# A change to a kernel

A Trainium2 kernel in raw Bass. Each change is traced through the code before it is run; then its result is given, and at the end why.

## The inputs

The reference program's inputs, by name, type and shape:

~~~text
x: float32 [625, 768]
src: int32 [20625]
dst: int32 [20625]
L0_gnn_W: float32 [768, 768]
L0_gnn_b: float32 [768]
L0_ffn_norm1_w: float32 [768]
L0_ffn_norm3_w: float32 [768]
L0_ffn_gate_w: float32 [8, 768]
L0_ffn_w1: float32 [8, 1024, 768]
L0_ffn_b1: float32 [8, 1024]
L0_ffn_w2: float32 [8, 768, 1024]
L0_ffn_b2: float32 [8, 768]
L0_ffn_w3: float32 [8, 1024, 768]
L0_ffn_b3: float32 [8, 1024]
L0_ffn_fc1_w: float32 [2048, 768]
L0_ffn_fc1_b: float32 [2048]
L0_ffn_fc2_w: float32 [768, 2048]
L0_ffn_fc2_b: float32 [768]
L1_gnn_W_fc: float32 [64, 64]
L1_gnn_attn_l: float32 [12, 64]
L1_gnn_attn_r: float32 [12, 64]
L1_gnn_W_res: float32 [64, 64]
L1_ffn_norm_w: float32 [768]
L1_ffn_router_w: float32 [8, 768]
L1_ffn_gate_w: float32 [8, 1536, 768]
L1_ffn_up_w: float32 [8, 1536, 768]
L1_ffn_down_w: float32 [8, 768, 1536]
~~~

## The kernel

This version passes the check below. Parts that the changes do not touch are left out, as marked.

~~~python
# ... lines 1 to 6 stand in the diff
I32 = mybir.dt.int32
ALU = mybir.AluOpType
ACT = mybir.ActivationFunctionType
AX = mybir.AxisListType
T, D, H = 625, 768, 12
HD = D // H
EDGES = 20625
NE = 8
I0, IS, I1 = 1024, 2048, 1536
# ... lines 16 to 22 stand in the diff
GS = 214
NG = 3
RING = 4
WS = 64.0
NEG = -1e30
BANK = 512
C_ZERO, C_ALL = 2, 11
# ... lines 30 to 35 stand in the diff
        self.lead = 1 if gated else 0
        self.wide = D * (3 if gated else 2)
        self.cols = self.wide + (2 if bias else 0)
        self.raw = [sem(f"{name}_unit_loaded{r}") for r in range(RING)]
        self.hi = sem(f"{name}_unit_high")
        self.lo = sem(f"{name}_unit_low")
        self.up = sem(f"{name}_up_done")
# ... lines 43 to 56 left out
def bass_gnn_moe_stack(nc, x, src, dst, gnn_w, vecs, gate0, gate1, units0, units_s, units1,
                       bias_out, w_heads, attn_lr, out):
    ctx = ExitStack()
    with ctx:
        def sb(name, shape, dt=F32):
            return ctx.enter_context(nc.sbuf_tensor(name, shape, dt))
        def sem(name):
            return ctx.enter_context(nc.semaphore(name))
# ... lines 65 to 68 left out
        xres = sb("xres", [P, NT, D])
        z = sb("z", [P, NT, D])
        xf = sb("xf", [P, NT, D])
        big = sb("big", [128, 7500])
        ext = sb("ext", [128, 6500])
        cds = sb("cds", [P, NT, T])
        mask = sb("mask", [P, NT, T], BF16)
        raw01 = sb("raw01", [128, 2, 3 * D + 2])
        wh = sb("wh", [128, RING, 3 * D], F16)
        wl = sb("wl", [128, RING, 3 * D], F16)
        ident = sb("ident", [128, 128])
        ones = sb("ones", [128, 128])
        tri = sb("tri", [P, P])
        vec = sb("vec", [P, 2, D])
        gates = sb("gates", [128, 2, KC, NE])
# ... lines 84 to 89 stand in the diff
        dinv = sb("dinv", [P, NT])
        sm = sb("sm", [P, 16, NT, NE])
        s8 = sb("s8", [P, 8, NE])
        cst8 = sb("cst8", [P, 3, NT, NE])
        tabf = sb("tabf", [1, 3, NTAB, NE])
        tab1 = sb("tab1", [1, 4, NTAB + 1])
        tabi = sb("tabi", [1, 2, NTAB + 1], I32)
        slots_f = sb("slots_f", [P, 2, NT])
        slots_i = sb("slots_i", [P, 2, NT], I32)
        wts = sb("wts", [P, 2, NT])
        dot = sb("dot", [1, 1])
        cmb = sb("cmb", [P, NT, NE + 1])
        cmbT = sb("cmbT", [NE + 1, T])
        cols = sb("cols", [P, 12, NT])
        a12 = sb("a12", [P, 2, NT, H + 1])
        region = lambda t, a, n: t[:, a:a + n]
        tD = region(big, 0, KC * T).rearrange("p (c n) -> p c n", c=KC)
        CT = big[0:P, 3750:3750 + NT * T].rearrange("p (t n) -> p t n", t=NT)
        a1T = big[0:H, 3750:4375]
        a1m = big[0:H, 4375:5625].rearrange("p (s n) -> p s n", s=2)
        xrows = region(big, 0, 2 * D).rearrange("p (t d) -> p t d", t=2)
        yrows = region(big, 1536, 2 * D).rearrange("p (t d) -> p t d", t=2)
        xTh = region(big, 3072, 768).bitcast(F16).rearrange("p (c n) -> p c n", c=KC)
        xTl = region(big, 3840, 768).bitcast(F16).rearrange("p (c n) -> p c n", c=KC)
        sbuf = region(big, 4608, 512).rearrange("p (s n) -> p s n", s=2)
        tbuf = region(big, 5120, 512).rearrange("p (s n) -> p s n", s=2)
        hh = region(big, 5632, 256).bitcast(F16).rearrange("p (s n) -> p s n", s=2)
# ... lines 117 to 123 stand in the diff
        sides = region(big, 3840, 1875).bitcast(F16).rearrange("p (s q n) -> p s q n", s=3, q=2)
        outT = region(big, 5715, T)
        outn = big[0:P, 6340:6340 + NT * HD].rearrange("p (t e) -> p t e", t=NT)
        pT = ext[0:P, 0:6250].bitcast(F16).rearrange("p (s q k n) -> p s q k n", s=2, q=2, k=NT)
        ident16 = sb("ident16", [128, 128], F16)
# ... lines 129 to 134 stand in the diff
                 big[0:P, 0:NT * T].rearrange("p (s n) -> p s n", s=NT)]
        values = wh[0:P, :, :].rearrange("p a n -> p (a n)")[:, 0:NT * 2 * D]\
            .rearrange("p (t h e) -> p t h e", t=NT, h=H)
        wheads = wl32[:, 640:896]
        alr = ext[0:P, 0:2 * D].rearrange("p (a n) -> p a n", a=2)
        prod = ext[0:P, 1536:1536 + 2 * D].rearrange("p (a n) -> p a n", a=2)
# ... lines 141 to 147 stand in the diff
        def tiles5(two_banks, parts):
            return two_banks[0:parts, 0:NT * 128].rearrange("p (t n) -> p t n", t=NT)[:, :, 0:P]
        prob32 = prob
# ... lines 151 to 156 stand in the diff
        def side_bank(s, t=None):
            v = bank(2, 2).bitcast(F16)[:, s * NT * 128:(s + 1) * NT * 128].rearrange("p (t n) -> p t n", t=NT)
            return v[:, :, 0:P] if t is None else v[:, t, 0:P]
        def yT(ph):
            return region(big, 6152, KC * ph.n).rearrange("p (c n) -> p c n", c=KC)
        def y_bank(b, n, ph):
            return bank(b, n).rearrange("p (c n) -> p c n", c=2 * n)[:, :, 0:ph.n]
        s_const = sem("s_const")
        s_fence = sem("s_fence")
        s_x = sem("s_x")
        s_edge = sem("s_edge")
        s_wg = sem("s_wg")
        s_vec = [sem(f"s_vec{i}") for i in range(2)]
        s_small = sem("s_small")
        s_zero = sem("s_zero")
        s_v = sem("s_v")
        s_sq = sem("s_sq")
# ... lines 174 to 181 stand in the diff
        s_rowsok = sem("s_rowsok")
        s_tp = sem("s_tp")
        s_tpe = sem("s_tpe")
        s_hmm = sem("s_hmm")
        s_hev = sem("s_hev")
        s_agg = sem("s_agg")
# ... lines 188 to 266 left out
        def ffn_sync(sp, ph, n_pass, routed):
# ... lines 268 to 272 left out
            def load(i, e, u):
                g = i * ph.ic + u
                sp.wait_ge(ph.hi, g + 1)
                sp.wait_ge(ph.lo, g + 1)
                w = units[id(ph)]
                unit = w[bass.ds(e, 1), u, :, :].rearrange("a p n -> p (a n)") if routed else w[u, :, :]
                sp.dma_start(raw[u % RING][:, 0:ph.cols], unit).then_inc(ph.raw[u % RING], 16)
# ... lines 280 to 308 left out
        def ffn_scalar(act, ph, n_pass):
            half = ph.n // 2
            def high(i, u):
# ... lines 312 to 316 left out
                nc.scalar.activation(wh[:, u % RING, 0:ph.wide], raw[u % RING][:, 0:ph.wide], ACT.Copy,
                                     scale=WS).then_inc(ph.hi, 1)
            def x_high(i):
                for k in range(3):
                    act.wait_ge(ph.xt, i * 3 + k + 1)
                    src_ = bank(6 + k % 2).rearrange("p (c n) -> p c n", c=2)[:, :, 0:ph.n]
                    nc.scalar.activation(xTh[:, 2 * k:2 * k + 2, 0:ph.n], src_, ACT.Copy).then_inc(ph.xhi, 1)
            def rows_out(i, r):
                act.wait_ge(ph.yt, i * 3 + r + 1)
                act.wait_ge(ph.yfree, i + 1)
                nc.scalar.activation(yrows.rearrange("p t d -> p (t d)")[0:half, r * BANK:(r + 1) * BANK],
                                     bank(3)[0:half, :], ACT.Copy).then_inc(ph.yr, 1)
# ... lines 329 to 331 left out
            with act.Fori(0, n_pass) as i:
                for u in range(ph.ic):
# ... lines 334 to 336 left out
                    if ph.bias:
                        act.wait_ge(ph.hi, g + 1 + RING)
                        bias = bsm[:, u % RING, 0:1]
                    else:
                        bias = 0.0
                    a = bank(4 + u % 2)[:, 0:ph.n]
                    nc.scalar.activation(sbuf[:, u % 2, 0:ph.n], a, ACT.Silu, bias=bias,
                                         scale=1.0 / WS).then_inc(ph.silu, 1)
# ... lines 345 to 349 left out
                nc.scalar.activation(yT(ph)[:, 0:4, :], y_bank(0, 2, ph), ACT.Copy,
                                     scale=1.0 / WS).then_inc(ph.ya, 1)
            for r in range(3):
                rows_out(n_pass, r)
        def ffn_vector(dve, ph, n_pass):
            def low(i, u):
# ... lines 356 to 360 left out
                nc.vector.scalar_tensor_tensor(
                    out=wl[:, u % RING, 0:ph.wide], in0=raw[u % RING][:, 0:ph.wide], scalar=WS,
                    in1=wh[:, u % RING, 0:ph.wide], op0=ALU.mult, op1=ALU.subtract).then_inc(ph.lo, 1)
            def x_low(i):
                for k in range(3):
                    dve.wait_ge(ph.xhi, i * 3 + k + 1)
                    src_ = bank(6 + k % 2).rearrange("p (c n) -> p c n", c=2)[:, :, 0:ph.n]
                    nc.vector.tensor_tensor(xTl[:, 2 * k:2 * k + 2, 0:ph.n], src_,
                                            xTh[:, 2 * k:2 * k + 2, 0:ph.n], ALU.subtract).then_inc(ph.xlo, 1)
# ... lines 370 to 373 left out
            with dve.Fori(0, n_pass) as i:
                for u in range(ph.ic):
# ... lines 376 to 380 left out
                    if ph.gated:
                        gate = bank(4 + u % 2)[:, 256:256 + ph.n]
                        t_ = tbuf[:, u % 2, 0:ph.n]
                        if ph.bias:
                            dve.wait_ge(ph.lo, g + 1 + RING)
                            nc.vector.scalar_tensor_tensor(out=t_, in0=gate, scalar=bsm[:, u % RING, 1:2],
                                                           in1=s_, op0=ALU.add, op1=ALU.mult).then_inc(ph.hseq, 1)
                        else:
                            nc.vector.tensor_tensor(t_, gate, s_, ALU.mult).then_inc(ph.hseq, 1)
                        dve.wait_ge(ph.hseq, g * 2 + 1)
                        nc.vector.tensor_scalar(h_, t_, 1.0 / WS, None, ALU.mult).then_inc(ph.hseq, 1)
                        dve.wait_ge(ph.hseq, g * 2 + 2)
                        nc.vector.scalar_tensor_tensor(out=l_, in0=t_, scalar=1.0 / WS, in1=h_, op0=ALU.mult,
                                                       op1=ALU.subtract).then_inc(ph.h, 1)
                    else:
                        nc.vector.tensor_copy(h_, s_).then_inc(ph.hseq, 1)
                        dve.wait_ge(ph.hseq, g + 1)
                        nc.vector.tensor_tensor(l_, s_, h_, ALU.subtract).then_inc(ph.h, 1)
# ... lines 399 to 401 left out
                nc.vector.tensor_scalar(yT(ph)[:, 4:6, :], y_bank(2, 1, ph), 1.0 / WS, None,
                                        ALU.mult).then_inc(ph.yv, 1)
        def ffn_tensor(pe, ph, n_pass):
# ... lines 405 to 432 left out
            def down(i, u, first, last):
                g = i * ph.ic + u
                if first:
# ... lines 436 to 440 left out
                for c in range(KC):
                    o = ps[:, c * 256:c * 256 + ph.n]
                    w_ = slice(w0 + c * 128, w0 + (c + 1) * 128)
                    for k, (r_, l_) in enumerate(((hs, wh), (ls, wh), (hs, wl))):
                        ins = nc.tensor.matmul(o, l_[:, u % RING, w_], r_, start=first and k == 0 and c % 2 == 0,
                                               stop=last and k == 2, skip_group_check=True)
# ... lines 447 to 461 left out
            with pe.Fori(0, n_pass) as i:
# ... lines 463 to 474 left out
            for r in range(3):
                out_transposed(n_pass, r)
        def lagged(op, j, m, lag, first):
            if m >= lag:
                op(j, m - lag)
            elif not first:
# ... lines 481 to 489 stand in the diff
            sp.dma_start(gates[:, 0, :, :], gate0.rearrange("(c p) e -> p c e", p=128)).then_inc(s_small, 16)
            sp.dma_start(gates[:, 1, :, :], gate1.rearrange("(c p) e -> p c e", p=128)).then_inc(s_small, 16)
            sp.dma_start(bout[:, :], bias_out).then_inc(s_small, 16)
            sp.wait_ge(s_const, C_ZERO)
            sp.dma_start(x_slots.rearrange("(t p) d -> p t d", p=B // 2),
                         raw01[0:B // 2, 0:1, 0:D].to_broadcast([B // 2, 2 * NTAB + 2, D])).then_inc(s_zero, 16)
            sp.dma_start(x_shared.rearrange("(t p) d -> p t d", p=GS // 2),
                         raw01[0:GS // 2, 0:1, 0:D].to_broadcast([GS // 2, 2 * NG + 2, D])).then_inc(s_zero, 16)
            sp.dma_start(y_slots[(NE + 1) * B:(NPMAX + 1) * B, :].rearrange("(t p) d -> p t d", p=B // 2),
                         raw01[0:B // 2, 0:1, 0:D].to_broadcast([B // 2, 2 * (NPMAX - NE), D])).then_inc(s_zero, 16)
            sp.wait_ge(s_zero, 48)
            sp.wait_ge(s_fence, ENGINES * F_GRAPH)
            sp.dma_start(vec[:, 0, :], vecs[2, :].partition_broadcast(P)).then_inc(s_vec[0], 16)
            sp.wait_ge(s_fence, ENGINES * F_MHA)
            sp.dma_start(vec[:, 1, :], vecs[3, :].partition_broadcast(P)).then_inc(s_vec[1], 16)
            sp.wait_ge(s_rowsok, R_XF0)
            sp.dma_start(x_shared[0:T, :].rearrange("(t p) d -> p t d", p=P), xf[:, :, :]).then_inc(s_lx, 16)
            ffn_sync(sp, ph_s, NG, False)
            sp.wait_ge(s_fence, ENGINES * F_SHARED)
            sp.dma_start(xf[:, :, :], y_shared[GS:GS + T, :].rearrange("(t p) d -> p t d", p=P)).then_inc(s_ys, 16)
            ffn_sync(sp, ph_0, passes(sp), True)
            sp.wait_ge(s_wh, 1)
            for q in range(2):
                for m in range(2):
                    sp.dma_start(wheads[64 * q:64 * q + 64, 128 * m + 64 * q:128 * m + 64 * q + 64],
                                 w_heads[:, m, :]).then_inc(s_al, 16)
            for a in range(2):
                sp.dma_start(alr[:, a, :], attn_lr[a, :].partition_broadcast(P)).then_inc(s_al, 16)
            sp.wait_ge(s_fence, ENGINES * F_ROUTE1)
            ffn_sync(sp, ph_1, passes(sp), True)
            for t in range(NT):
                sp.wait_ge(s_add, NT + t + 1)
                sp.dma_start(out[t * P:(t + 1) * P, :], xres[:, t, :]).then_inc(s_done, 16)
            sp.wait_ge(s_done, 16 * NT)
        @block.gpsimd
        def _(pool):
# ... lines 526 to 531 left out
                pool.sem_inc(ph.yr, 1)
                pool.sem_inc(ph.yfree, 1)
            pool.sem_inc(s_pT, NT)
            for s_ in (s_exp, s_rm):
                pool.sem_inc(s_, 2)
            for s_ in (s_mTl, s_mfin, s_madd, s_gTl, s_gfin, s_gadd):
# ... lines 538 to 544 stand in the diff
            nc.gpsimd.memset(ones[:, :], 1.0).then_inc(s_const, 1)
            pool.wait_ge(s_const, 4)
            nc.gpsimd.affine_select(out=ident[:, :], in_=ident[:, :], compare_op=ALU.not_equal, fill=1.0, base=0,
                                    pattern=[[-1, 128]], channel_multiplier=1).then_inc(s_const, 1)
            nc.gpsimd.affine_select(out=tri[:, :], in_=ones[0:P, 0:P], compare_op=ALU.is_gt, fill=0.0, base=0,
                                    pattern=[[1, P]], channel_multiplier=-1).then_inc(s_const, 1)
            for k, (base, step) in enumerate(((0, 1), (B, B), ((NE - 1) * B, -B))):
                nc.gpsimd.iota(cst8[:, k, :, :], pattern=[[0, NT], [step, NE]], base=base, channel_multiplier=0,
                               allow_small_or_imprecise_dtypes=True).then_inc(s_const, 1)
            nc.gpsimd.iota(tabf[:, 0, :, :], pattern=[[1, NTAB], [0, NE]], base=-NE, channel_multiplier=0,
                           allow_small_or_imprecise_dtypes=True).then_inc(s_const, 1)
            nc.gpsimd.iota(tab1[:, 0, :], pattern=[[1, NTAB + 1]], base=0, channel_multiplier=0,
                           allow_small_or_imprecise_dtypes=True).then_inc(s_const, 1)
            def scatter(layer):
                pool.wait_ge(s_slot, layer + 1)
                pool.wait_ge(s_zero, 48)
                for k in range(2):
                    for t in range(NT):
                        pool.indirect_dma_start(
                            out=x_slots, out_offset=bass.IndirectOffsetOnAxis(ap=slots_i[:, k, t:t + 1], axis=0),
                            in_=xf[:, t, :], in_offset=None).then_inc(s_scat, 16)
                pool.wait_ge(s_scat, (layer + 1) * 16 * 2 * NT)
            def gather():
                for t in range(NT):
                    for k in range(2):
                        pool.indirect_dma_start(
                            out=rows[t][k], out_offset=None, in_=y_slots,
                            in_offset=bass.IndirectOffsetOnAxis(ap=slots_i[:, k, t:t + 1], axis=0)
                        ).then_inc(s_gat[t], 16)
            def join(layer):
                if layer == 0:
                    pool.wait_ge(s_ys, 16)
                    for t in range(NT):
                        nc.gpsimd.tensor_tensor(z[:, t, :], z[:, t, :], xf[:, t, :], ALU.add).then_inc(s_joined, 1)
                for t in range(NT):
                    pool.wait_ge(s_joined, t + 1 if layer == 0 else 2 * NT)
                    nc.gpsimd.tensor_tensor(xres[:, t, :], xres[:, t, :], z[:, t, :], ALU.add)\
                        .then_inc(s_joined, 1)
            fence(pool, F_GRAPH)
            with pool.Fori(0, H) as h:
                pool.wait_ge(s_mfin, h + 2)
                at = z[:, :, bass.ds(h * HD, HD)]
                nc.gpsimd.tensor_tensor(at, at, outn, ALU.add).then_inc(s_madd, 1)
# ... lines 588 to 597 left out
            def head_added(h):
                pool.wait_ge(s_gfin, h + 2)
                at = z[:, :, bass.ds(h * HD, HD)] if not isinstance(h, int) else z[:, :, h * HD:(h + 1) * HD]
                nc.gpsimd.tensor_tensor(at, at, outn, ALU.add).then_inc(s_gadd, 1)
            def gat_turn(j, first):
                for m in range(10):
                    q, t = divmod(m, 5)
                    pool.wait_ge(s_rm, j * 10 + m + 3)
                    nc.gpsimd.tensor_tensor(prob[:, m % 5, :], prob[:, m % 5, :], cds[:, m % 5, :],
                                            ALU.mult).then_inc(s_pc, 1)
                    if t == 2 and not first:
                        head_added(j * 2 + q - 2)
            gat_turn(0, True)
            with pool.Fori(1, H // 2) as j:
# ... lines 612 to 621 left out
        def _(act):
            count = {"sq": 0, "tpa": 0}
            def root():
                count["sq"] += 1
                act.wait_ge(s_var, count["sq"])
                nc.scalar.activation(rs[:, 1, :], rs[:, 0, :], ACT.Sqrt).then_inc(s_sq, 1)
            def squares():
                count["sq"] += 1
                act.wait_ge(s_var, count["sq"])
                for t in range(NT):
                    ins = nc.scalar.activation(xf[:, t, :], z[:, t, :], ACT.Square, accum_out=rs[:, 0, t:t + 1])
                ins.then_inc(s_sq, 1)
            def transposed_out():
                for c in range(1, KC, 2):
                    act.wait_ge(s_tp, KC * (count["tpa"] // 3) + c + 1)
# ... lines 637 to 652 stand in the diff
                                     tiles5(bank(4 + 2 * (i % 2), 2), P), ACT.Copy).then_inc(s_cda, 1)
            root()
            fence(act, F_GRAPH)
            root()
            squares()
            root()
            act.wait_ge(s_rowsok, R_XN0)
            for t in range(NT):
                nc.scalar.activation(vst[t][:, :, 0:2, :], heads_twice(t), ACT.Copy).then_inc(s_vh, 1)
            act.wait_ge(s_zero, 48)
            def sides_out(h, q):
                act.wait_ge(s_sides, h + 1)
                for s, scale in ((0, 0.5), (1, 0.25)):
                    ins = nc.scalar.activation(sides[:, s, q, :].rearrange("p (t n) -> p t n", t=NT),
                                               side_bank(s), ACT.Copy, scale=scale)
                ins.then_inc(s_sidea, 1)
            def exp(j, m):
                act.wait_ge(s_mx, j * 10 + m + 1)
                nc.scalar.activation(prob32[:, m % 2, :], score_bank(m), ACT.Exp,
                                     bias=cols[:, m // 5, m % 5:m % 5 + 1],
                                     accum_out=cols[:, 2 + m // 5, m % 5:m % 5 + 1]).then_inc(s_exp, 1)
            def high(j, m):
# ... lines 675 to 677 left out
                nc.scalar.activation(pT[:, 0, q, :, t * P:(t + 1) * P], tiles5(bank(4, 2), P), ACT.Copy)\
                    .then_inc(s_mTh, 1)
            def sum_out(j, m):
                act.wait_ge(s_mpv, j * 10 + 5 * (m // 5) + 10)
                nc.scalar.activation(outT, bank(6, 2)[:, 0:T], ACT.Copy).then_inc(s_mout, 1)
            def mha_turn(j, first, last):
                for m in range(10):
                    q, t = divmod(m, 5)
                    if t == NT - 1 and not (first and q == 0):
                        sum_out(j, m)
                    lagged(high, j, m, 1, first)
                    exp(j, m)
                    if t == 2 and not (last and q == 1):
# ... lines 691 to 693 left out
            with act.Fori(1, H // 2 - 1) as j:
# ... lines 695 to 722 left out
            for t in range(NT):
                nc.scalar.activation(values[:, t, :, 0:HD], xf[:, t, :].rearrange("p (h e) -> p h e", h=H),
                                     ACT.Copy).then_inc(s_gvh, 1)
            def branches(j, m):
# ... lines 727 to 732 left out
                nc.scalar.activation(prob[:, m % 5, :], terms[q][:, m % 5, :], ACT.Exp,
                                     bias=cols[:, 2 + q, m % 5:m % 5 + 1])
                nc.scalar.activation(slow[:, m % 2, :], terms[q][:, m % 5, :], ACT.Exp, scale=0.2,
                                     bias=cols[:, 4 + q, m % 5:m % 5 + 1]).then_inc(s_ge, 1)
# ... lines 737 to 746 left out
            def gat_sum_out(h):
                act.wait_ge(s_pv, h * 5 + 15)
                nc.scalar.activation(outT, bank(6, 2)[:, 0:T], ACT.Copy).then_inc(s_gout, 1)
# ... lines 750 to 776 left out
        def _(dve):
            count = {"v": 0, "sq": 0, "tp": 0, "route": 0}
            def step(ins):
                count["v"] += 1
                ins.then_inc(s_v, 1)
                dve.wait_ge(s_v, count["v"])
            def root_of(dst_):
                count["sq"] += 1
                dve.wait_ge(s_sq, count["sq"])
                step(nc.vector.reciprocal(dst_, rs[:, 1, :]))
                step(nc.vector.tensor_tensor(rs[:, 2, :], dst_, dst_, ALU.mult))
                step(nc.vector.tensor_tensor(rs[:, 2, :], rs[:, 2, :], rs[:, 0, :], ALU.mult))
                step(nc.vector.tensor_scalar(rs[:, 2, :], rs[:, 2, :], -0.5, 1.5, ALU.mult, ALU.add))
                step(nc.vector.tensor_tensor(dst_, dst_, rs[:, 2, :], ALU.mult))
            def layernorm():
                for t in range(NT):
                    for k in range(2):
                        ins = nc.vector.bn_stats(st[:, t, k, :], xres[:, t, k * D // 2:(k + 1) * D // 2])
                step(ins)
                for t in range(NT):
                    ins = nc.vector.bn_aggr(mv[:, t, :], st[:, t, :, :].rearrange("p a b -> p (a b)"))
                step(ins)
                nc.vector.tensor_scalar(rs[:, 0, :], mv[:, :, 1], 1e-5, None, ALU.add).then_inc(s_var, 1)
                root_of(rs[:, 3, :])
                for t in range(NT):
                    ins = nc.vector.tensor_scalar(z[:, t, :], xres[:, t, :], mv[:, t, 0:1], rs[:, 3, t:t + 1],
                                                  ALU.subtract, ALU.mult)
                step(ins)
            def rmsnorm(eps, v, n_vec):
                nc.vector.tensor_scalar(rs[:, 2, :], rs[:, 3, :], 1.0, None, ALU.mult).then_inc(s_var, 1)
                count["sq"] += 1
                dve.wait_ge(s_sq, count["sq"])
                nc.vector.tensor_scalar(rs[:, 0, :], rs[:, 0, :], 1.0 / D, eps, ALU.mult, ALU.add)\
                    .then_inc(s_var, 1)
                root_of(rs[:, 3, :])
                dve.wait_ge(s_vec[v], n_vec)
                for t in range(NT):
                    ins = nc.vector.scalar_tensor_tensor(out=xf[:, t, :], in0=z[:, t, :], scalar=rs[:, 3, t:t + 1],
                                                         in1=vec[:, v, :], op0=ALU.mult, op1=ALU.mult)
                ins.then_inc(s_rowsok, 1)
            def transposed_out():
                for c in range(0, KC, 2):
                    dve.wait_ge(s_tp, KC * (count["tp"] // 3) + c + 1)
# ... lines 820 to 855 stand in the diff
                ins = nc.vector.tensor_reduce(rs[:, 0, i:i + 1], cds[:, i, :], AX.X, ALU.add)
                ins.then_inc(s_cdv, 1)
            dve.wait_ge(s_cdv, NT)
            nc.vector.tensor_scalar(rs[:, 0, :], rs[:, 0, :], 1.0, None, ALU.add).then_inc(s_var, 1)
            root_of(dinv[:, :])
            dve.wait_ge(s_hev, NT)
            for t in range(NT):
                ins = nc.vector.tensor_scalar(xf[:, t, :], xf[:, t, :], dinv[:, t:t + 1], None, ALU.mult)
# ... lines 864 to 866 left out
            nc.vector.memset(dot[0:1, 0:1], 0.0).then_inc(s_rowsok, 1)
            for i in range(NT):
                dve.wait_ge(s_agg, i + 1)
                step(nc.vector.tensor_tensor(z[:, i, :], ps[0:P, (i % 2) * 1024:(i % 2) * 1024 + D], xf[:, i, :],
                                             ALU.add))
                nc.vector.scalar_tensor_tensor(out=xres[:, i, :], in0=z[:, i, :], scalar=dinv[:, i:i + 1],
                                               in1=xres[:, i, :], op0=ALU.mult, op1=ALU.add).then_inc(s_aggv, 1)
            dve.wait_ge(s_aggv, NT)
            fence(dve, F_GRAPH)
            layernorm()
            rmsnorm(1e-5, 1, 16)
            for t in range(NT):
                dve.wait_ge(s_vh, t + 1)
                nc.vector.tensor_tensor(vst[t][:, :, 2:4, :], heads_twice(t), vst[t][:, :, 0:2, :],
                                        ALU.subtract).then_inc(s_vl, 1)
            def side_out(h, q):
                dve.wait_ge(s_sidea, h + 1)
                nc.vector.tensor_scalar(sides[:, 2, q, :].rearrange("p (t n) -> p t n", t=NT), side_bank(2),
                                        0.25, None, ALU.mult).then_inc(s_sidev, 1)
# ... lines 886 to 889 left out
            def low(j, m):
                q, t = divmod(m, 5)
                dve.wait_ge(s_mTh, j * 10 + m + 1)
                nc.vector.tensor_tensor(pT[:, 1, q, :, t * P:(t + 1) * P], tiles5(bank(4, 2), P),
                                        pT[:, 0, q, :, t * P:(t + 1) * P], ALU.subtract).then_inc(s_mTl, 1)
# ... lines 895 to 925 left out
            def route(layer):
# ... lines 927 to 935 left out
                nc.vector.tensor_tensor(tmp, lg, bc(top), ALU.subtract).then_inc(s_lge, 1)
# ... lines 937 to 940 left out
                for k in range(2):
                    of = p if k == 0 else p2
# ... lines 943 to 951 left out
                nc.vector.tensor_tensor(sel, oh[0], oh[1], ALU.add).then_inc(s_rd, 1)
                if layer == 0:
# ... lines 954 to 957 left out
                    nc.vector.tensor_tensor(cmb[:, :, 0:NE], tmp, cand, ALU.add).then_inc(s_cm, 1)
# ... lines 959 to 965 left out
                at = 1
                for k, d in enumerate((1, 2, 4)):
                    step(nc.vector.tensor_copy(s8[:, 2 + k, :], s8[:, at, :]))
                    step(nc.vector.tensor_tensor(s8[:, 2 + k, d:NE], s8[:, at, d:NE], s8[:, at, 0:NE - d], ALU.add))
                    at = 2 + k
# ... lines 971 to 991 left out
            def combine(layer):
# ... lines 993 to 1002 left out
                for t in range(NT):
# ... lines 1004 to 1007 left out
                    nc.vector.scalar_tensor_tensor(out=xres[:, t, :], in0=rows[t][1],
                                                   scalar=wts[:, 1, t:t + 1], in1=xres[:, t, :],
                                                   op0=ALU.mult, op1=ALU.add).then_inc(s_add, 1)
            rmsnorm(1e-5, 0, 32)
            dve.wait_ge(s_rowsok, R_XF0)
# ... lines 1013 to 1025 left out
            nc.vector.memset(dot[0:1, 0:1], 0.0).then_inc(s_rowsok, 1)
# ... lines 1027 to 1040 left out
            for t in range(NT):
                dve.wait_ge(s_gvh, t + 1)
                nc.vector.tensor_tensor(values[:, t, :, HD:2 * HD], xf[:, t, :].rearrange("p (h e) -> p h e", h=H),
                                        values[:, t, :, 0:HD], ALU.subtract).then_inc(s_gvl, 1)
            def own_row(h, q):
                col = ident[0:H, bass.ds(h, 1)] if not isinstance(h, int) else ident[0:H, h:h + 1]
                nc.vector.tensor_scalar(a1m[:, q, :], a1T, col, None, ALU.mult).then_inc(s_am, 1)
# ... lines 1048 to 1051 left out
            def shifts(h, q):
# ... lines 1053 to 1055 left out
                nc.vector.tensor_tensor(cols[:, 8, :], cols[:, q, :], a2, ALU.add).then_inc(s_gseq, 1)
                dve.wait_ge(s_gseq, h * 3 + 1)
                nc.vector.scalar_tensor_tensor(out=cols[:, 9, :], in0=cols[:, 8, :], scalar=0.2, in1=cols[:, 8, :],
                                               op0=ALU.mult, op1=ALU.max).then_inc(s_gseq, 1)
                dve.wait_ge(s_gseq, h * 3 + 2)
                nc.vector.tensor_tensor(cols[:, 2 + q, :], a2, cols[:, 9, :], ALU.subtract).then_inc(s_gseq, 1)
                nc.vector.scalar_tensor_tensor(out=cols[:, 4 + q, :], in0=a2, scalar=0.2, in1=cols[:, 9, :],
                                               op0=ALU.mult, op1=ALU.subtract).then_inc(s_gb, 1)
# ... lines 1064 to 1073 left out
            def gat_low(j, m):
                q, t = divmod(m, 5)
                dve.wait_ge(s_gTh, j * 10 + m + 1)
                nc.vector.tensor_tensor(pT[:, 1, q, :, t * P:(t + 1) * P], tiles5(bank(4, 2), P),
                                        pT[:, 0, q, :, t * P:(t + 1) * P], ALU.subtract).then_inc(s_gTl, 1)
# ... lines 1079 to 1091 left out
            def gat_turn(j, first):
                for m in range(10):
# ... lines 1094 to 1100 left out
                    if t == 2 and not first:
                        gat_fin(h - 2, q)
                    lagged(gat_low, j, m, 3, first)
                    if t == 3 and not (first and q == 0):
# ... lines 1105 to 1108 left out
            with dve.Fori(1, H // 2) as j:
# ... lines 1110 to 1118 left out
            for t in range(NT):
                ins = nc.vector.scalar_tensor_tensor(out=xres[:, t, :], in0=z[:, t, :], scalar=0.0,
                                                     in1=xres[:, t, :], op0=ALU.max, op1=ALU.add)
            step(ins)
            layernorm()
            rmsnorm(1e-6, 1, 32)
            dve.wait_ge(s_rowsok, R_XF1)
# ... lines 1126 to 1132 left out
        def _(pe):
# ... lines 1134 to 1140 left out
                    o = bank(4 + 2 * (c % 2), 2)
                    for t in range(NT):
                        ins = nc.tensor.transpose(o[:, t * 128:t * 128 + P], rows_[:, t, c * 128:(c + 1) * 128],
                                                  ident[0:P, 0:P])
                    ins.then_inc(s_tp, 1)
                    count["tp"] += 1
# ... lines 1147 to 1157 stand in the diff
                for n0, n1 in ((0, BANK), (BANK, D)):
                    for c in range(KC):
                        ins = nc.tensor.matmul(ps[0:P, (t % 2) * 1024 + n0:(t % 2) * 1024 + n1],
# ... lines 1161 to 1186 stand in the diff
                o = bank(4 + 2 * (i % 2), 2)
                for k in range(NT):
                    ins = nc.tensor.transpose(o[0:P, k * 128:k * 128 + P], CT[:, k, i * P:(i + 1) * P],
                                              ident[0:P, 0:P])
                ins.then_inc(s_cT, 1)
            pe.wait_ge(s_rowsok, R_HS)
            for i in range(NT):
                if i >= 2:
                    pe.wait_ge(s_aggv, i - 1)
                for n0, n1 in ((0, BANK), (BANK, D)):
                    for k in range(NT):
                        ins = nc.tensor.matmul(ps[0:P, (i % 2) * 1024 + n0:(i % 2) * 1024 + n1],
                                               CT[:, k, i * P:(i + 1) * P], xf[:, k, n0:n1],
# ... lines 1200 to 1203 left out
            def parts(t, h, part):
                v = vst[t][:, bass.ds(h, 1), part:part + 2, :] if not isinstance(h, int) \
                    else vst[t][:, h:h + 1, part:part + 2, :]
                return v.rearrange("p a c e -> p (a c e)")
            def sides_transposed(h):
                for s, part in enumerate((1, 0, 2)):
# ... lines 1210 to 1212 left out
            def scores(j, m, last):
# ... lines 1214 to 1216 left out
                if t == 4 and not (last and q == 1):
# ... lines 1218 to 1220 left out
                for n0, n1 in ((0, BANK), (BANK, T)):
# ... lines 1222 to 1273 left out
            def route(layer, n_transposed, ok):
                pe.wait_ge(s_rowsok, ok)
# ... lines 1276 to 1311 left out
            pe.wait_ge(s_rowsok, R_Z1)
# ... lines 1313 to 1434 left out
~~~

## The check

Each version is built for the chip and then run in the instruction-level simulator with its race detector on. The run must end, and the outputs must be finite and agree with the reference within bounds. A version can fail by a data race, a semaphore race, a deadlock, NaN or inf, wrong values, a read of memory that it has not written, or a refusal by the build. The simulator fills memory that was never written with NaN and refuses most reads of bytes that still belong to an earlier tile.

## Change 1, to the kernel above

~~~diff
--- before.py
+++ after.py
@@ -1,6 +1,7 @@
 import concourse.bass as bass
 from concourse import mybir
 from contextlib import ExitStack
+import struct
 F32 = mybir.dt.float32
 F16 = mybir.dt.float16
 BF16 = mybir.dt.bfloat16
@@ -16,7 +17,12 @@
 P, NT = 125, 5
 KC = D // 128
 EC = EDGES // P
-EU = 3
+EU = 5
+GROUPS = ((0, 6), (6, 12), (12, 18), (18, 23), (23, 28), (28, 33))
+TP, TH, TQ = 628, 314, 157
+FIELD = 4096.0
+SHIFT = 66.0
+ROUND = 1.5 * 2.0 ** 35
 B = 176
 NPMAX = NE + (2 * T - NE) // B
 NTAB = NPMAX + 1
@@ -30,6 +36,8 @@
 F_GRAPH, F_MHA, F_ROUTE0, F_SHARED, F_EXP0, F_LAYER0, F_GAT, F_ROUTE1, F_EXP1 = range(1, 10)
 R_Z0, R_HS, R_XN0, R_XF0, R_Z1, R_XF1 = range(1, 7)
 N_RD = 1
+def f16_pair(v):
+    return struct.unpack("<f", struct.pack("<ee", v, v))[0]
 class Phase:
     def __init__(self, sem, name, ic, gated, bias, n, rows):
         self.ic, self.gated, self.bias, self.n, self.rows = ic, gated, bias, n, rows
@@ -84,6 +92,8 @@
         bout = sb("bout", [NE + 1, D])
         edges_i = sb("edges_i", [P, 2, EC], I32)
         edges_f = sb("edges_f", [P, 2, EC])
+        field = edges_i[:, 0, :].bitcast(F32)
+        upper = edges_i[:, 1, :].bitcast(F32)
         st = sb("st", [P, NT, 2, 6])
         mv = sb("mv", [P, NT, 2])
         rs = sb("rs", [P, 4, NT])
@@ -117,7 +127,6 @@
         hl = region(big, 5888, 256).bitcast(F16).rearrange("p (s n) -> p s n", s=2)
         bsm = region(big, 6144, 8).rearrange("p (s n) -> p s n", s=RING)
         wg = region(ext, 0, KC * D).rearrange("p (c n) -> p c n", c=KC)
-        hot = ext[0:P, 4608:4608 + 1875].bitcast(F16).rearrange("p (s a n) -> p s a n", s=EU, a=2)
         vst = [(wh if t < 3 else wl)[0:P, :, :].rearrange("p a n -> p (a n)")
                [:, (t % 3) * H * 256:(t % 3 + 1) * H * 256].rearrange("p (h c e) -> p h c e", h=H, c=4)
                for t in range(NT)]
@@ -129,6 +138,12 @@
         both = sb("both", [128, HD])
         raw32 = raw01[0:P, :, :].rearrange("p a n -> p (a n)")
         wl32 = wl[:, :, :].rearrange("p a n -> p (a n)").bitcast(F32)
+        wh32 = wh[:, :, :].rearrange("p a n -> p (a n)").bitcast(F32)
+        hot = wl32[:, 0:EU * (TP + TH) // 2].bitcast(F16).rearrange("p (s n) -> p s n", s=EU)
+        hot2 = wl32[:, 0:EU * (TP + TH) // 2].rearrange("p (s n) -> p s n", s=EU)
+        low_v = wl32[0:P, 2400:2400 + NT * TH].rearrange("p (t n) -> p t n", t=NT)
+        high_r = wh32[0:P, 0:NT * TH].rearrange("p (t n) -> p t n", t=NT)
+        high_v = wh32[0:P, 1600:1600 + NT * TH].rearrange("p (t n) -> p t n", t=NT)
         prob = raw32[:, 0:NT * T].rearrange("p (s n) -> p s n", s=NT)
         slow = raw32[:, NT * T:(NT + 2) * T].rearrange("p (s n) -> p s n", s=2)
         terms = [wl32[0:P, 0:NT * T].rearrange("p (s n) -> p s n", s=NT),
@@ -141,7 +156,7 @@
         rows = [[(big if t < 4 else ext)[0:P, (t % 4 * 2 + k) * D:(t % 4 * 2 + k + 1) * D] for k in range(2)]
                 for t in range(NT)]
         raw = [raw01[:, 0, :], raw01[:, 1, :], region(ext, 0, 3 * D + 2), region(ext, 2400, 3 * D + 2)]
-        iota16 = sb("iota16", [P, T], F16)
+        iota16 = sb("iota16", [P, TP], F16)
         ps = ctx.enter_context(nc.psum_tensor("ps", [128, 8 * BANK], F32))
         def bank(b, n=1):
             return ps[:, b * BANK:(b + n) * BANK]
@@ -151,6 +166,10 @@
         def heads_twice(t):
             v = xf[:, t, :].rearrange("p (h e) -> p h e", h=H)
             return v.unsqueeze(2).to_broadcast([P, H, 2, HD])
+        def count_banks(g):
+            at = (g + 1) % 2 * 4
+            b = bank(at, 4)[0:P, :].rearrange("p (t n) -> p t n", t=4)
+            return b[:, :, 0:TH], b[:, 0:2, TH:TH + TQ]
         def score_bank(m, n0=0, n1=T):
             at = (0, 1, 0, 0, 1)[m % 5] * 1024
             return ps[0:P, at + n0:at + n1]
@@ -174,8 +193,8 @@
         s_var = sem("s_var")
         s_hot = sem("s_hot")
         s_cmm = sem("s_cmm")
-        s_ct = sem("s_ct")
-        s_ctv = sem("s_ctv")
+        s_high = sem("s_high")
+        s_unp = sem("s_unp")
         s_cT = sem("s_cT")
         s_cda = sem("s_cda")
         s_cdv = sem("s_cdv")
@@ -481,9 +500,13 @@
                 op(j - 1, m - lag + 10)
         @block.sync
         def _(sp):
-            sp.dma_start(xres[:, :, :], x.rearrange("(t p) d -> p t d", p=P)).then_inc(s_x, 16)
-            sp.dma_start(edges_i[:, 0, :], src.rearrange("(p c) -> p c", p=P)).then_inc(s_edge, 16)
-            sp.dma_start(edges_i[:, 1, :], dst.rearrange("(p c) -> p c", p=P)).then_inc(s_edge, 16)
+            for a, ends in enumerate((src, dst)):
+                rows_e = ends.rearrange("(p c) -> p c", p=P)
+                for p0, p1 in ((0, 112), (112, P)):
+                    sp.dma_start(edges_i[p0:p1, a, :], rows_e[p0:p1, :]).then_inc(s_edge, 16)
+            rows_x = x.rearrange("(t p) d -> p t d", p=P)
+            for p0, p1 in ((0, 112), (112, P)):
+                sp.dma_start(xres[p0:p1, :, :], rows_x[p0:p1, :, :]).then_inc(s_x, 16)
             sp.dma_start(wg[:, :, :], gnn_w.rearrange("(c p) n -> p c n", p=128)).then_inc(s_wg, 16)
             for v in range(2):
                 sp.dma_start(vec[:, v, :], vecs[v, :].partition_broadcast(P)).then_inc(s_vec[v], 16)
@@ -538,7 +561,7 @@
                 pool.sem_inc(s_, 1)
             for s_ in (s_mpv, s_pv):
                 pool.sem_inc(s_, 2 * NT)
-            nc.gpsimd.iota(iota16[:, :], pattern=[[1, T]], base=0, channel_multiplier=0,
+            nc.gpsimd.iota(iota16[:, :], pattern=[[1, TP]], base=0, channel_multiplier=0,
                            allow_small_or_imprecise_dtypes=True).then_inc(s_const, 1)
             nc.gpsimd.memset(raw01[:, 0, 0:D], 0.0).then_inc(s_const, 1)
             nc.gpsimd.memset(ident[:, :], 0.0).then_inc(s_const, 1)
@@ -637,16 +660,26 @@
                     nc.scalar.activation(tD[:, c, :].rearrange("p (t n) -> p t n", t=NT),
                                          tiles5(bank(6, 2), 128), ACT.Copy).then_inc(s_tpa, 1)
                     count["tpa"] += 1
+            def upper_counts(g):
+                act.wait_ge(s_cmm, GROUPS[g][1] * EU)
+                if g:
+                    act.wait_ge(s_unp, 3 * g)
+                main, tail = count_banks(g)
+                nc.scalar.activation(high_r[:, 0:4, :], main, ACT.Copy, bias=ROUND).then_inc(s_high, 1)
+                nc.scalar.activation(high_r[:, 4, :].rearrange("p (a n) -> p a n", a=2), tail, ACT.Copy,
+                                     bias=ROUND).then_inc(s_high, 1)
+                act.wait_ge(s_high, 3 * g + 2)
+                nc.scalar.activation(high_v[:, :, :], high_r[:, :, :], ACT.Copy, scale=1.0 / FIELD,
+                                     bias=-ROUND / FIELD).then_inc(s_high, 1)
+            upper_counts(0)
             root()
+            for g in range(1, len(GROUPS)):
+                upper_counts(g)
             transposed_out()
             for t in range(NT):
                 act.wait_ge(s_hmm, t + 1)
                 nc.scalar.activation(xf[:, t, :], ps[0:P, (t % 2) * 1024:(t % 2) * 1024 + D], ACT.Copy)\
                     .then_inc(s_hev, 1)
-            act.wait_ge(s_cmm, EC)
-            for i in range(NT):
-                nc.scalar.activation(CT[:, i, 0:4 * P], ps[0:P, i * BANK:i * BANK + 4 * P], ACT.Copy)\
-                    .then_inc(s_ct, 1)
             for i in range(NT):
                 act.wait_ge(s_cT, i + 1)
                 nc.scalar.activation(cds[:, i, :].rearrange("p (k n) -> p k n", k=NT),
@@ -820,36 +853,95 @@
                     nc.vector.tensor_copy(tD[:, c, :].rearrange("p (t n) -> p t n", t=NT),
                                           tiles5(bank(4, 2), 128)).then_inc(s_tpe, 1)
                     count["tp"] += 1
-            dve.wait_ge(s_edge, 32)
-            nc.vector.tensor_copy(edges_f[:, :, :], edges_i[:, :, :])
-            dve.wait_ge(s_x, 16)
-            layernorm()
-            nc.vector.memset(a12[:, :, :, :], 0.0).then_inc(s_rowsok, 1)
+            def row_stats(t):
+                for k in range(2):
+                    ins = nc.vector.bn_stats(st[:, t, k, :], xres[:, t, k * D // 2:(k + 1) * D // 2])
+                return ins
+            def row_means():
+                for t in range(NT):
+                    ins = nc.vector.bn_aggr(mv[:, t, :], st[:, t, :, :].rearrange("p a b -> p (a b)"))
+                step(ins)
+                nc.vector.tensor_scalar(rs[:, 0, :], mv[:, :, 1], 1e-5, None, ALU.add).then_inc(s_var, 1)
+            def row_normed(t):
+                return nc.vector.tensor_scalar(z[:, t, :], xres[:, t, :], mv[:, t, 0:1], rs[:, 3, t:t + 1],
+                                               ALU.subtract, ALU.mult)
+            nc.vector.memset(hot2[96:128, :, 0:TP // 2], f16_pair(1.0))
+            step(nc.vector.memset(hot2[96:128, :, TP // 2:(TP + TH) // 2], f16_pair(-SHIFT)))
+            dve.wait_ge(s_const, C_ALL)
+            dve.wait_ge(s_edge, 64)
+            step(nc.vector.tensor_copy(edges_f[:, :, :], edges_i[:, :, :]))
+            step(nc.vector.tensor_scalar(upper, edges_f[:, 1, :], float(TH - 1), None, ALU.is_ge))
+            nc.vector.tensor_scalar(field, upper, FIELD - 1.0, 1.0, ALU.mult, ALU.add)
+            step(nc.vector.scalar_tensor_tensor(out=edges_f[:, 1, :], in0=upper, scalar=-float(TH - 1),
+                                                in1=edges_f[:, 1, :], op0=ALU.mult, op1=ALU.add))
+            def one_hot(c):
+                s = c % EU
+                if c >= EU:
+                    dve.wait_ge(s_cmm, c - EU + 1)
+                nc.vector.tensor_scalar(hot[0:P, s, 0:TP], iota16[:, :], edges_f[:, 0, c:c + 1], None, ALU.is_equal)
+                nc.vector.tensor_scalar(hot[0:P, s, TP:TP + TH], iota16[:, 0:TH], edges_f[:, 1, c:c + 1],
+                                        field[:, c:c + 1], ALU.is_equal, ALU.mult).then_inc(s_hot, 1)
+            def lower_counts(g):
+                dve.wait_ge(s_high, 3 * g + 3)
+                main, tail = count_banks(g)
+                nc.vector.scalar_tensor_tensor(out=low_v[:, 0:4, :], in0=high_v[:, 0:4, :], scalar=-FIELD, in1=main,
+                                               op0=ALU.mult, op1=ALU.add)
+                nc.vector.scalar_tensor_tensor(out=low_v[:, 4, :].rearrange("p (a n) -> p a n", a=2),
+                                               in0=high_v[:, 4, :].rearrange("p (a n) -> p a n", a=2),
+                                               scalar=-FIELD, in1=tail, op0=ALU.mult, op1=ALU.add).then_inc(s_unp, 1)
+            def upper_added(g):
+                to, of = CT[:, :, TH - 1:T], high_v[:, :, 0:T - TH + 1]
+                if g == 0:
+                    nc.vector.tensor_copy(to, of).then_inc(s_unp, 1)
+                else:
+                    dve.wait_ge(s_unp, 3 * g)
+                    nc.vector.tensor_tensor(to, to, of, ALU.add).then_inc(s_unp, 1)
+            def lower_added(g):
+                dve.wait_ge(s_unp, 3 * g + 2)
+                to, of = CT[:, :, 0:TH - 1], low_v[:, :, 0:TH - 1]
+                shift = SHIFT * EU * (GROUPS[g][1] - GROUPS[g][0])
+                if g == 0:
+                    nc.vector.tensor_scalar(to, of, shift, None, ALU.add).then_inc(s_unp, 1)
+                else:
+                    nc.vector.scalar_tensor_tensor(out=to, in0=of, scalar=shift, in1=to, op0=ALU.add,
+                                                   op1=ALU.add).then_inc(s_unp, 1)
+            for g, (j0, j1) in enumerate(GROUPS):
+                for j in range(j0, j1):
+                    for c in range(j * EU, (j + 1) * EU):
+                        one_hot(c)
+                    if g and j == j0 + 1:
+                        lower_counts(g - 1)
+                    if g and j == j0 + 2:
+                        upper_added(g - 1)
+                    if g and j == j0 + 3:
+                        lower_added(g - 1)
+                    if j == 2:
+                        dve.wait_ge(s_x, 32)
+                    if 2 <= j <= 6:
+                        ins = row_stats(j - 2)
+                        if j == 6:
+                            step(ins)
+                    if j == 10:
+                        row_means()
+                    if j == 12:
+                        root_of(rs[:, 3, :])
+                    if j in (16, 17, 18, 22, 23):
+                        ins = row_normed((16, 17, 18, 22, 23).index(j))
+                        if j == 23:
+                            step(ins)
+                            nc.vector.memset(a12[:, :, :, :], 0.0).then_inc(s_rowsok, 1)
+            g = len(GROUPS) - 1
+            lower_counts(g)
+            upper_added(g)
+            lower_added(g)
             transposed_out()
             dve.wait_ge(s_vec[0], 16)
-            dve.wait_ge(s_const, C_ALL)
             nc.vector.tensor_copy(ident16[:, :], ident[:, :])
             for a in range(2):
                 nc.vector.tensor_copy(both[64 * a:64 * a + 64, :], ident[64 * a:64 * a + 64, 64 * a:64 * a + 64])
             for t in range(NT):
                 ins = nc.vector.tensor_tensor(xres[:, t, :], xres[:, t, :], vec[:, 0, :], ALU.add)
             step(ins)
-            def one_hot(j, s, first=False):
-                c = j * EU + s
-                if not first:
-                    dve.wait_ge(s_cmm, c - EU + 1)
-                for a in range(2):
-                    col = edges_f[:, a, bass.ds(c, 1)] if not isinstance(c, int) else edges_f[:, a, c:c + 1]
-                    ins = nc.vector.tensor_scalar(hot[:, s, a, :], iota16[:, :], col, None, ALU.is_equal)
-                ins.then_inc(s_hot, 1)
-            for s in range(EU):
-                one_hot(0, s, True)
-            with dve.Fori(1, EC // EU) as j:
-                for s in range(EU):
-                    one_hot(j, s)
-            dve.wait_ge(s_cmm, EC)
-            nc.vector.tensor_copy(CT[:, 0:4, 4 * P:T], bank(5)[0:P, 0:4 * P].rearrange("p (t n) -> p t n", t=4))
-            nc.vector.tensor_copy(CT[:, 4, 4 * P:T], bank(6)[0:P, 0:P]).then_inc(s_ctv, 1)
             for i in range(NT):
                 dve.wait_ge(s_cda, i + 1)
                 nc.vector.tensor_scalar(mask[:, i, :], cds[:, i, :], 0.0, NEG, ALU.is_equal, ALU.mult)
@@ -1147,11 +1239,31 @@
             def transposed(k):
                 pe.wait_ge(s_tpe, 3 * k)
                 pe.wait_ge(s_tpa, 3 * k)
+            def edge_chunk(c, g, first, last):
+                s, at = c % EU, (g + 1) % 2 * 4 * BANK
+                pe.wait_ge(s_hot, c + 1)
+                k = P + 1
+                for i in range(4):
+                    nc.tensor.matmul(ps[:, at + i * BANK:at + i * BANK + TH], hot[0:k, s, i * P:i * P + 128],
+                                     hot[0:k, s, TP:TP + TH], start=first, stop=last, skip_group_check=True)
+                for i in range(2):
+                    ins = nc.tensor.matmul(ps[:, at + i * BANK + TH:at + i * BANK + TH + TQ],
+                                           hot[0:k, s, 4 * P:4 * P + 128],
+                                           hot[0:k, s, TP + i * TQ:TP + (i + 1) * TQ], start=False, stop=last,
+                                           skip_group_check=True)
+                ins.then_inc(s_cmm, 1)
             pe.wait_ge(s_const, C_ALL)
+            for g, (j0, j1) in enumerate(GROUPS):
+                if g >= 2:
+                    pe.wait_ge(s_unp, 3 * g - 5)
+                for c in range(j0 * EU, j1 * EU):
+                    edge_chunk(c, g, c == j0 * EU, c == j1 * EU - 1)
             pe.wait_ge(s_rowsok, R_Z0)
+            pe.wait_ge(s_unp, 3 * len(GROUPS) - 5)
             transpose_rows(z)
             transposed(1)
             pe.wait_ge(s_wg, 16)
+            pe.wait_ge(s_unp, 3 * len(GROUPS) - 2)
             for t in range(NT):
                 if t >= 2:
                     pe.wait_ge(s_hev, t - 1)
@@ -1161,26 +1273,7 @@
                                                tD[:, c, t * P:(t + 1) * P], wg[:, c, n0:n1],
                                                start=c == 0, stop=c == KC - 1)
                 ins.then_inc(s_hmm, 1)
-            def edge_chunk(j, s, first, last):
-                pe.wait_ge(s_hot, j * EU + s + 1)
-                for i in range(NT):
-                    src_ = hot[:, s, 0, i * P:(i + 1) * P]
-                    nc.tensor.matmul(ps[0:P, i * BANK:i * BANK + 4 * P], src_, hot[:, s, 1, 0:4 * P],
-                                     start=first, stop=last, skip_group_check=True)
-                    at = 5 * BANK + i * P if i < 4 else 6 * BANK
-                    ins = nc.tensor.matmul(ps[0:P, at:at + P], src_, hot[:, s, 1, 4 * P:T],
-                                           start=first and i in (0, 4), stop=last, skip_group_check=True)
-                ins.then_inc(s_cmm, 1)
-            pe.wait_ge(s_hev, NT)
-            for s in range(EU):
-                edge_chunk(0, s, s == 0, False)
-            with pe.Fori(1, EC // EU - 1) as j:
-                for s in range(EU):
-                    edge_chunk(j, s, False, False)
-            for s in range(EU):
-                edge_chunk(EC // EU - 1, s, False, s == EU - 1)
-            pe.wait_ge(s_ct, NT)
-            pe.wait_ge(s_ctv, 1)
+            pe.wait_ge(s_unp, 3 * len(GROUPS))
             for i in range(NT):
                 if i >= 2:
                     pe.wait_ge(s_cda, i - 1)
~~~

### Trace

1. Hunks in order.
 - Imports gain `struct`. `EU` goes 3 to 5; `GROUPS`, `TP`, `TH`, `TQ`, `FIELD`, `SHIFT`, `ROUND` and `f16_pair` are new.
 - `field` and `upper` alias `edges_i`. `hot` moves from `ext` to `wl`; `low_v` sits in `wl`, `high_r` and `high_v` in `wh`. `iota16` grows to 628 columns. `count_banks` is new.
 - Semaphores `s_ct`, `s_ctv` become `s_high`, `s_unp`.
 - The SP loads of edges and x split in two (112 and 13 partitions).
 - ACT gains `upper_counts` and loses the CT copies.
 - DVE interleaves one-hot, unpacking and layernorm.
 - PE counts edges first, in banks 4-7 and 0-3 alternately.

2. Layout. `wl` holds 4*2304 f16 = 4608 fp32. `hot` takes 5*942/2 = 2355; `low_v` takes 2400 to 3970. In `wh32`, `high_r` is 0 to 1570 and `high_v` 1600 to 3170. No overlap. The next printed user of these buffers, `vst`, comes later: `vst` is written by ACT after `fence(act, F_GRAPH)`. `CT` is big 3750 to 6875 and `tD` is 0 to 3750, so early CT writes do not meet tD. SBUF growth is 12 bytes a partition in `iota16` at most.

3. Is every byte that PE reads written? PE reads `hot[0:126]`. The one-hots write partitions 0-124. Partition 125 comes from the memsets on 96-127: `hot2[96:128, :, 0:314]` is f16 columns 0-627 and `314:471` is 628-941. `f16_pair(1.0)` is 0x3C003C00 and `f16_pair(-66)` is 0xD420D420, both finite and exact fp32. The memsets are completed by `step` before the one-hots overwrite 96-124. Stationary slices are `i*125 : i*125+128`, the last 500:628, inside TP. Closed.

4. Edge preparation. `s_edge` gets four DMAs, 64, and the wait is for 64, the full total. `edges_f` is copied under `step` before `upper` overwrites `edges_i`. `upper` = dst >= 313. `field` = 1 or 4096. dst becomes dst - 313*upper, range 0..312 or 0..311. `field` has no step of its own, but the following instruction has one, and VectorE is a strict FIFO; a DVE result is used only after that later semaphore. The two pointer scalars, `edges_f` and `field`, share one dtype (fp32), and the Trainium skill on the Vector engine requires two such scalars to have the same dtype. `s_const` C_ALL is waited for before `iota16` is read.

5. Do the packed numbers survive? A cell holds low + 4096*high - 66*chunks. Groups have 30 or 25 chunks, so the offset is 1980 or 1650. The low count is at most 3750 or 3125, so low - offset lies in -1980..1770 or -1650..1475, within ±2048. The maximum is 3750*4096 = 15.36M, below 2^24, so fp32 accumulation is exact. `ROUND` is 1.5*2^35, where the fp32 spacing is 2^12 = 4096, so the Copy with bias rounds to 4096*high. The second Copy gives (1.5*2^23 + high) - 1.5*2^23 = high, exactly. `lower_counts` subtracts 4096*high, and `lower_added` adds 66*5*6 = 1980 or 1650. Correct. iota values to 627 and 4096 are exact in f16. The scalar bias is an immediate on Copy, and ACTIVATE takes immediates.

6. PSUM flags. Group 0 uses banks 4-7, 314 columns each. Main matmuls carry `start=first` over 128 partitions, which clears a whole bank's bits per the Trainium skill's PSUM page. The tails, at columns 314-470 of the first two banks, carry `start=False` and follow the mains, so on chunk 0 they meet clear bits and overwrite, then accumulate. 314+157 = 471, below 512. Tail halves 0:157 and 157:314 match `high_r[:, 4, :]` split as 2x157. Closed.

7. Does PE reuse a bank too early? At g=2 it waits `s_unp` 1, which is `lower_counts(0)`; that waited `s_high` 3, so ACT has also read. g=3: 4, `lower_counts(1)`. g=5: 10, `lower_counts(3)`. DVE alone increments `s_unp`, three per group, so these values are unambiguous. ACT and DVE never read one bank together, because DVE waits for all three `s_high` increments.

8. Does the schedule cycle? DVE at j=7 issues c=35..39, needing `s_cmm` up to 35; PE group 1 has no bank wait. `lower_counts(0)` then needs `s_high` 3, from `s_cmm` 30. ACT next sits in `root()`, needing `s_var` 1, sent at j=10. DVE at j=12 issues c=60..64 (`s_cmm` 60; group 1 ends there) and waits `s_sq` 1; ACT has only that root ahead of it. `upper_counts(1)` needs `s_cmm` 60 and `s_unp` 3, the latter from j=9. At j=13 `s_cmm` 65 needs group 2 started, which needs `s_unp` 1. A middle group: g=3 spans 18-22, unpacked at j=24-26. Last: c=164 gives `s_cmm` 165 = 33*5; ACT's g=5 needs `s_unp` 15, from j=31. No cycle.

9. Buffer reuse in unpacking. ACT rewrites `high_r` and `high_v` only after `s_unp` 3g, all three reads of the earlier group. `lower_added(g)` waits 3g+2, so `low_v` has landed. `upper_added(g)` waits 3g, so CT's earlier additions have landed. CT columns 313:625 take 312 columns of `high_v`, and 0:313 take 313 of `low_v`; the whole row is covered.

10. Layernorm pieces. `s_x` 32 is waited for at j=2. Stats run at j=2..6 with a step, means at 10, root at 12, normalising at 16, 17, 18, 22, 23 with a step before `s_rowsok` 1. xres is altered only later, after `transposed_out`.

11. Hand-over on PE. Transposes use banks 4-7 and wait `s_unp` 13 = `lower_counts(4)`, whose banks are 4-7. The h matmuls use banks 0-3 and wait 16 = `lower_counts(5)`, banks 0-3. CT transposes wait 18, the last `lower_added`; their banks 4-7 were emptied under `transposed(1)`. The removed `s_hev` wait by PE before counting is no longer needed; the aggregation into banks 0-3 follows `R_HS`, which DVE gives after `s_hev` NT. ACT's `transposed_out` follows all its counts, and no PE transpose is awaited before that.

12. Nothing found fails. The riskiest new access is the PE reuse of count banks read by two engines; `pe.wait_ge(s_unp, 3 * g - 5)` closes it. Lines left out could still use a changed name, but no printed line shows that. The forecast is a pass.

Verdict before the run: it passes the check (chance of passing: 85 in 100).

### Result

The version passed the check. It also gave the right result on a Trainium2 chip.

## Why change 1 passed

A near version failed with a data race:

~~~text
RaceCondition: Serialization hazard (Pool instruction with Q7 core 6 writing SBUF partitions 96-111 then Pool instruction with Q7 core 0 writing SBUF partitions 96-111): the earlier instruction is Pool instruction #7 and engine Pool is only synchronized with Pool instructions through #4 when the current instruction issues; two Q7 cores both reading, or both writing, the same 16 SBUF partitions at the same time can corrupt data and hang the Pool engine (seen on trn2 hardware). Make the Pool engine wait for the earlier instruction's completion before it issues the current one.
Earlier instruction:
[cut]
~~~

From that version to this one:

~~~diff
--- before.py
+++ after.py
@@ -2,4 +2,5 @@
 from concourse import mybir
 from contextlib import ExitStack
+import struct
 F32 = mybir.dt.float32
 F16 = mybir.dt.float16
@@ -32,8 +33,10 @@
 NEG = -1e30
 BANK = 512
-C_ZERO, C_ALL = 2, 13
+C_ZERO, C_ALL = 2, 11
 F_GRAPH, F_MHA, F_ROUTE0, F_SHARED, F_EXP0, F_LAYER0, F_GAT, F_ROUTE1, F_EXP1 = range(1, 10)
 R_Z0, R_HS, R_XN0, R_XF0, R_Z1, R_XF1 = range(1, 7)
 N_RD = 1
+def f16_pair(v):
+    return struct.unpack("<f", struct.pack("<ee", v, v))[0]
 class Phase:
     def __init__(self, sem, name, ic, gated, bias, n, rows):
@@ -138,4 +141,5 @@
         wh32 = wh[:, :, :].rearrange("p a n -> p (a n)").bitcast(F32)
         hot = wl32[:, 0:EU * (TP + TH) // 2].bitcast(F16).rearrange("p (s n) -> p s n", s=EU)
+        hot2 = wl32[:, 0:EU * (TP + TH) // 2].rearrange("p (s n) -> p s n", s=EU)
         low_v = wl32[0:P, 2400:2400 + NT * TH].rearrange("p (t n) -> p t n", t=NT)
         high_r = wh32[0:P, 0:NT * TH].rearrange("p (t n) -> p t n", t=NT)
@@ -561,9 +565,7 @@
                            allow_small_or_imprecise_dtypes=True).then_inc(s_const, 1)
             nc.gpsimd.memset(raw01[:, 0, 0:D], 0.0).then_inc(s_const, 1)
-            nc.gpsimd.memset(hot[96:128, :, 0:TP], 1.0).then_inc(s_const, 1)
-            nc.gpsimd.memset(hot[96:128, :, TP:TP + TH], -SHIFT).then_inc(s_const, 1)
             nc.gpsimd.memset(ident[:, :], 0.0).then_inc(s_const, 1)
             nc.gpsimd.memset(ones[:, :], 1.0).then_inc(s_const, 1)
-            pool.wait_ge(s_const, 6)
+            pool.wait_ge(s_const, 4)
             nc.gpsimd.affine_select(out=ident[:, :], in_=ident[:, :], compare_op=ALU.not_equal, fill=1.0, base=0,
                                     pattern=[[-1, 128]], channel_multiplier=1).then_inc(s_const, 1)
@@ -864,4 +866,6 @@
                 return nc.vector.tensor_scalar(z[:, t, :], xres[:, t, :], mv[:, t, 0:1], rs[:, 3, t:t + 1],
                                                ALU.subtract, ALU.mult)
+            nc.vector.memset(hot2[96:128, :, 0:TP // 2], f16_pair(1.0))
+            step(nc.vector.memset(hot2[96:128, :, TP // 2:(TP + TH) // 2], f16_pair(-SHIFT)))
             dve.wait_ge(s_const, C_ALL)
             dve.wait_ge(s_edge, 64)
~~~

The change adds a constant row to `hot`: partition 125 must hold 1.0 and -66 so that the matmul over `P + 1` rows subtracts the shift. The engine that fills it is the delicate point. This version fills partitions 96-127 from the Vector engine with two `hot2[96:128, ...]` memsets, the second under `step`, before the one-hots rewrite partitions up to 124.

The near version did the same with two `nc.gpsimd.memset(hot[96:128, ...])`, followed by memsets of `ident` and `ones`, with no wait until `pool.wait_ge(s_const, 6)`. In a Pool instruction the Q7 cores are counted from the operand's start partition. So for an operand starting at 96, core 0 writes 96-111, while for one starting at 0, core 6 writes those partitions. The message names exactly this pair: core 6, then core 0, on 96-111, with Pool synchronised only through #4. The later instruction must be a `hot` memset, since no other printed Pool instruction before that wait writes from partition 96. The earlier one is likely the `raw01` memset just before it; the printed part of the message does not name it.

With the two memsets gone from Pool, the neighbouring memsets of `raw01`, `ident` and `ones` all start at partition 0, so each core keeps its own partitions. The rule comes from the message, which has core 6 and then core 0 writing the same partitions 96-111. `C_ALL` 11 and the wait of 4 match the removed increments.

The trace in hindsight. Step 3 decided it in part: it placed the two memsets on partitions 96-127 and ordered them by `step` before the one-hots, but it did not weigh why the Vector engine does the fill, which is where the near version raced. Step 12 instead called the "PE reuse of count banks" the riskiest access; that is closed by `s_unp`, as steps 7 and 11 counted.

Recounted: 2355 and 1570 words, 64 edge increments, 1980 and 1650 shifts, 15,360,000 below 2^24, and `s_unp` 13, 16 and 18 hold. Step 12 admits left-out lines. The run settles the schedule of step 8 and the packing of step 5 for this input, and the chip run gave right values.

To carry over. When a change fills part of a buffer from Pool at a start partition other than its neighbours', check whether different Q7 cores then share 16 partitions with no wait between; a Vector fill ordered by a semaphore avoids that.
